# A change to a kernel

A Trainium2 kernel in raw Bass. Each change is traced through the code before it is run; then its result is given, and at the end why.

## The inputs

From the reference program:

~~~python
kernel_name = 'mk_xattn_ffn_d2_seqx_r8_3f48c3'
~~~

The reference program's inputs, by name, type and shape:

~~~text
x: float32 [16, 64, 512]
ctx_4096: float32 [16, 64, 512]
L0_ffn_U1: float32 [512, 128]
L0_ffn_V1: float32 [128, 2752]
L0_ffn_U2: float32 [1376, 128]
L0_ffn_V2: float32 [128, 512]
L0_ffn_b1: float32 [2752]
L0_ffn_b2: float32 [512]
L1_xattn_Wq: float32 [1536, 512]
L1_xattn_Wk: float32 [384, 512]
L1_xattn_Wv: float32 [384, 512]
L1_xattn_Wo: float32 [512, 1536]
L1_ffn_gate_w: float32 [16, 512]
L1_ffn_bias: float32 [16]
L1_ffn_Wg: float32 [16, 256, 512]
L1_ffn_Wu: float32 [16, 256, 512]
L1_ffn_Wd: float32 [16, 512, 256]
L1_ffn_Sg: float32 [256, 512]
L1_ffn_Su: float32 [256, 512]
L1_ffn_Sd: float32 [512, 256]
~~~

## The kernel

This version passes the check below. Parts that the changes do not touch are left out, as marked.

~~~python
from contextlib import ExitStack
import concourse.bass as bass
from concourse import mybir
F32 = mybir.dt.float32
I32 = mybir.dt.int32
U32 = mybir.dt.uint32
ALU = mybir.AluOpType
ACT = mybir.ActivationFunctionType
AX_X = mybir.AxisListType.X
P = 128
B, S, D = 16, 64, 512
T = B * S
J = T // P
KC = D // P
DH = 8
RANK, INTER = 128, 1376
NF = -(-INTER // P)
LASTF = INTER - (NF - 1) * P
G, HG, HD = 4, 4, 96
NQT = G * 3
E, I, TOPK = 16, 256, 4
EW = (KC + I // P) * D
TILES = T * TOPK // P + E - 1
RING = 4
EPS = 1e-5
SCALE = float(HD) ** -0.5
def build(nc, x_d, ctx_d, ctxT_d, cst_d, u1_d, v1_d, u2_d, v2_d, b1_d, b2_d,
          wq_d, wk_d, wv_d, wo_d, gw_d, gb_d, we_d, ws_d, free_d, out_d):
    z_d = nc.dram_tensor("z_rows", (T + P, D), F32, kind="Internal").ap()
    id_d = nc.dram_tensor("slots", (P, 2 * P), F32, kind="Internal").ap()
    with ExitStack() as stack:
        def sb(name, shape, dt=F32):
            return stack.enter_context(nc.sbuf_tensor(name, shape, dt))
        def sem(name):
            return stack.enter_context(nc.semaphore(name))
        xr = sb("xr", [P, J, D])
        cst = sb("cst", [P, 4 * P + 176])
        zT = sb("zT", [P, KC, T])
# ... lines 39 to 44 left out
        ident, blk8, tri, ones = (cst[:, i * P:(i + 1) * P] for i in range(4))
# ... lines 46 to 62 left out
        v2 = r3[:, 4672:5184]
# ... lines 64 to 74 left out
        oz = rq[:, 2560:3072]
# ... lines 76 to 87 left out
        zgT = rq[:, 3072:3584].rearrange("p (n i) -> p n i", n=2)
        yrow = rq[:, 3584:4608].rearrange("p (n d) -> p n d", n=2)
        kvm = sb("kvm", [P, 2, P])
        gw = sb("gw", [P, KC, E])
# ... lines 92 to 107 left out
        gsc = sb("gsc", [P, 4, E])
# ... lines 109 to 112 left out
        mask = sb("mask", [P, J, E])
        mcum = sb("mcum", [P, J + 1, E])
        pos = sb("pos", [P, E])
# ... lines 116 to 121 left out
        tb = sb("tb", [P, 12, E])
# ... lines 123 to 126 left out
        ids = sb("ids", [P, P + 1], I32)
        wts = sb("wts", [P, P + 1])
        gidx = sb("gidx", [P, 2], I32)
        sidx = sb("sidx", [P, 2], I32)
        ps = stack.enter_context(nc.psum_tensor("ps", [P, 8, 512], F32))
        s_cst = sem("identity_and_blocks_loaded")
        s_tables = sem("count_constants_loaded")
        s_c = [sem(f"context_rows_loaded{j}") for j in range(J)]
        s_x = [sem(f"x_rows_loaded{j}") for j in range(J)]
# ... lines 136 to 154 left out
        s_tr = sem("transposes_done")
        s_trc = sem("transposes_copied")
# ... lines 157 to 166 left out
        s_ptc = sem("rank_in_copied")
# ... lines 168 to 170 left out
        s_oz = sem("rank_out_done")
        s_ozc = sem("rank_out_copied")
        s_fo = sem("ffn_rows_done")
        s_x2 = sem("x2_done")
        s_q = sem("q_done")
        s_qca = sem("q_copied_act")
        s_qcv = sem("q_copied_dve")
# ... lines 178 to 183 left out
        s_op = sem("o_projection_done")
        s_x3 = sem("x3_done")
        s_zd = sem("z_rows_stored")
        s_g = sem("gate_logits_done")
        s_ge = sem("gate_exp_done")
        s_mk = sem("expert_mask_done")
        s_ps = sem("positions_done")
        s_tot = sem("expert_counts_done")
        s_free = sem("free_column_done")
        s_sl = sem("slots_done")
        s_sc = [sem(f"ids_scattered{k}") for k in range(TOPK)]
# ... lines 195 to 206 left out
        s_x4 = sem("x4_done")
# ... lines 208 to 228 left out
        lat_units = []
        for h in range(2):
            lat_units.append([("k", t, h, 1) for t in range(3)] + [("v", j, 1) for j in range(4 * h, 4 * h + 4)])
        prog = []
# ... lines 233 to 257 left out
                prog.append(("kv", fill.pop(0)))
            if 4 <= s:
                prog.append(("ln_t", 1, s - 4))
        for h in range(2):
            prog.append(("f_in", h))
            beside = {0: [(1, 6), (1, 7)], 1: [(2, j) for j in range(4)]}[h]
            for c in range(NF):
                prog.append(("f_gu", h, c))
# ... lines 266 to 272 left out
                    prog.append(("ln_z", *beside[i]))
                if c % 2 == 0 and 1 <= i <= len(beside):
                    prog.append(("ln_t", *beside[i - 1]))
            prog.append(("f_z", h, NF - 1))
            for j in range(4 * h, 4 * h + 4):
                prog.append(("f_out", j))
        for i, u in enumerate(lat_units[0]):
# ... lines 280 to 283 left out
                prog.append(("ln_z", 2, 4 + i))
            if 1 <= i < 5:
                prog.append(("ln_t", 2, 3 + i))
        for u in lat_units[1]:
            prog.append(("kv", u))
        for g in range(G):
            prog.append(("q", 0, g))
        NU = 2 * B
        for n in range(NU + 1):
            if n < NU:
                prog.append(("s", n))
            q, r = n // 8, n % 8
            if q < 3 and r % 2 == 0:
                prog.append(("q", q + 1, r // 2))
            for off, what in ((6, ("op0",)), (7, ("op1",)), (9, ("ln_stat", 3)), (10, ("ln_z", 3)),
                              (11, ("ln_t", 3)), (12, ("gate",)), (13, ("place",))):
                j, m = divmod(n - off, 4)
                if m == 0 and 0 <= j < J:
                    prog.append((*what, j))
            if 1 <= n <= NU:
                prog.append(("t", n - 1))
            if 2 <= n <= NU + 1:
                prog.append(("pv", n - 2))
            if n < NU:
                prog.append(("pn", n))
        prog += [("ln_stat", 3, J - 2), ("place", J - 3), ("sh_gu", 0), ("pv", NU - 1), ("ln_z", 3, J - 2), ("sh_t", 0),
                 ("op0", J - 1), ("op1", J - 1), ("ln_t", 3, J - 2), ("ln_stat", 3, J - 1), ("ln_z", 3, J - 1),
                 ("sh_gu", 1), ("gate", J - 2), ("ln_t", 3, J - 1), ("sh_d", 0), ("sh_t", 1), ("place", J - 2),
                 ("sh_gu", 2), ("gate", J - 1), ("sh_d", 1), ("sh_t", 2), ("sh_gu", 3), ("place", J - 1),
                 ("sh_d", 2), ("sh_t", 3), ("route", 0), ("sh_gu", 4), ("sh_d", 3), ("route", 1), ("sh_t", 4),
                 ("sh_gu", 5), ("sh_d", 4), ("route", 2), ("sh_t", 5), ("ids",), ("sh_gu", 6), ("sh_d", 5),
                 ("sh_t", 6), ("sh_gu", 7), ("sh_d", 6), ("sh_t", 7), ("sh_d", 7)]
        def order(kinds):
            return {step: i for i, step in enumerate(p for p in prog if p[0] in kinds)}
        TRN = order(("a_t", "ln_t", "t"))
        KVN = order(("kv",))
        LNN = order(("ln_z",))
        STN = order(("a_stat", "ln_stat"))
        block = stack.enter_context(nc.Block())
        def halves(unit):
            return slice(S * unit[-1], S * unit[-1] + S)
# ... lines 325 to 383 left out
        def _(pool):
            def link(ins, n=[0]):
                n[0] += 1
                ins.then_inc(chain_p, 1)
                pool.wait_ge(chain_p, n[0])
# ... lines 389 to 393 left out
            def root(col):
                stats[0] += 1
                pool.wait_ge(s_stat, stats[0])
                link(pool.tensor_scalar(ve[:, col:col + 1], mv[:, col, 1:2], EPS, None, ALU.add))
                pool.tensor_tensor(rstd[:, col:col + 1], ve[:, col:col + 1], half[:, :], ALU.pow).then_inc(s_rstd, 1)
# ... lines 399 to 433 left out
            def gather(i, par, wait_rows, n):
                col = pool.value_load(tab[0:1, bass.ds(i, 1)], min_val=0, max_val=P)
                if wait_rows is not None:
                    pool.wait_ge(s_tx, wait_rows)
                    pool.wait_ge(s_gx[par], n * 16)
                pool.tensor_copy(gidx[:, par:par + 1], ids[:, bass.ds(col, 1)]).then_inc(s_gi, 1)
                pool.wait_ge(s_gi, i + 1)
                pool.sem_inc(s_giw, 1)
                pool.indirect_dma_start(out=xrow[:, par, :], out_offset=None, in_=z_d,
                                        in_offset=bass.IndirectOffsetOnAxis(ap=gidx[:, par:par + 1], axis=0),
                                        ).then_inc(s_gx[par], 16)
            def add_rows(i, par):
                col = pool.value_load(tab[0:1, bass.ds(i, 1)], min_val=0, max_val=P)
                if not isinstance(i, int) or i:
                    pool.wait_ge(s_ys, 16 * i)
                pool.tensor_copy(sidx[:, par:par + 1], ids[:, bass.ds(col, 1)]).then_inc(s_si, 1)
                pool.wait_ge(s_si, i + 1)
                pool.wait_ge(s_yc, i + 1)
                pool.sem_inc(s_giw, 1)
                pool.indirect_dma_start(out=out_d, in_=yrow[:, par, :], in_offset=None,
                                        out_offset=bass.IndirectOffsetOnAxis(ap=sidx[:, par:par + 1], axis=0),
                                        compute_op=ALU.add).then_inc(s_ys, 16)
            gather(0, 0, None, 0)
            gather(1, 1, None, 0)
            pairs = pool.value_load(tab[0:1, 193:194], min_val=16, max_val=TILES // 2)
            last = pool.value_load(tab[0:1, 194:195], min_val=30, max_val=TILES - 3)
            gather(2, 0, 1, 1)
            gather(3, 1, 2, 1)
            pool.wait_ge(s_out, 16 * J)
            with pool.Fori(0, pairs - 1) as n:
                gather(2 * n + 4, 0, 2 * n + 3, n + 2)
                add_rows(2 * n, 0)
                gather(2 * n + 5, 1, 2 * n + 4, n + 2)
# ... lines 467 to 471 left out
        def _(act):
            act.dma_start(wv, wv_d.rearrange("p (k m) -> p k m", k=KC)).then_inc(s_wv, 16)
            for h in range(2):
                act.dma_start(ctxT[:, :, h * 256:(h + 1) * 256], ctxT_d[:, :, h * 256:(h + 1) * 256]).then_inc(s_ct[h], 16)
                if h == 0:
                    act.dma_start(wk, wk_d.rearrange("p (k m) -> p k m", k=KC)).then_inc(s_wk, 16)
            def copied(step, dst):
                n = TRN[step]
                act.wait_ge(s_tr, n + 1)
                act.copy(dst, ps[:, n % 2, :] if len(dst.shape) == 2 else
                         ps[:, n % 2, :].rearrange("p (k t) -> p k t", k=KC)).then_inc(s_trc, 1)
            def out_rows(j):
                act.wait_ge(s_x4, j + 1)
                act.dma_start(out_d[j * P:(j + 1) * P, :], xr[:, j, :]).then_inc(s_out, 16)
            for step in prog:
# ... lines 487 to 526 left out
                elif kind == "f_in":
                    h = step[1]
                    act.wait_ge(s_pt, h + 1)
                    act.copy(pT, ps[:, 7, :]).then_inc(s_ptc, 1)
                elif kind == "f_gu":
                    _, h, c = step
# ... lines 533 to 538 left out
                    act.wait_ge(s_gu, n + 1)
                    act.activation(hs[0:m, n % 2, :], ps[0:m, 2 + n % 2, :], ACT.Silu,
                                   bias=b1[0:m, c:c + 1]).then_inc(s_sil, 1)
                elif kind == "f_out" and step[1] % 4 == 0:
                    act.wait_ge(s_oz, step[1] // 4 + 1)
                    act.copy(oz, ps[:, 6, :]).then_inc(s_ozc, 1)
                elif kind == "q":
                    _, q, g = step
# ... lines 547 to 550 left out
                elif kind == "s":
                    n = step[1]
                    act.wait_ge(s_snm, n + 1)
                    if n >= 2:
                        act.wait_ge(s_tr, TRN[("t", n - 2)] + 1)
                    for u in range(4):
                        e = act.activation(prob[:, n % 2, u, :], ps[:, 2 + n % 2, u * P:(u + 1) * P], ACT.Exp,
# ... lines 558 to 564 left out
                    copied(step, probT[:, n % 2, :])
                elif kind == "gate":
                    j = step[1]
                    act.wait_ge(s_g, j + 1)
                    act.activation(gsc[:, 0, :], ps[:, 7, 0:E], ACT.Exp, scale=-1.0).then_inc(s_ge, 1)
                elif kind == "sh_gu":
                    j = step[1]
                    act.wait_ge(s_hg, j + 1)
                    act.activation(sg[:, j % 2, :], ps[:, 4 - 2 * (j % 2), 0:I], ACT.Silu).then_inc(s_hsil, 1)
                elif kind == "sh_t":
                    j = step[1]
                    act.wait_ge(s_ht, j + 1)
                    act.copy(zgT[:, j % 2, :], ps[:, 3, 0:I]).then_inc(s_htc, 1)
                elif kind == "ids":
                    act.wait_ge(s_idt, 1)
                    act.copy(ids[:, 0:P], ps[:, 0, 0:P])
                    act.copy(wts[:, 0:P], ps[:, 0, P:2 * P]).then_inc(s_ids, 1)
                elif kind == "sh_d" and step[1]:
                    out_rows(step[1] - 1)
            out_rows(J - 1)
            def x_copy(i, par):
                act.wait_ge(s_tx, i + 1)
                act.copy(xT[:, par, :], ps[:, par, :]).then_inc(s_txc, 1)
            def z_copy(i, par):
                act.wait_ge(s_tz, i + 1)
                act.copy(zgT[:, par, :], ps[:, 2 + par, 0:I]).then_inc(s_tzc, 1)
            def silu(i, par):
                act.wait_ge(s_eg, i + 1)
                act.activation(sg[:, par, :], ps[:, 4 + par, 0:I], ACT.Silu).then_inc(s_esil, 1)
            act.wait_ge(s_tabl, 1)
            pairs = act.value_load(tab[0:1, 193:194], min_val=16, max_val=TILES // 2)
            def act_step(i, par):
                x_copy(i + 1, 1 - par)
                if not isinstance(i, int) or i:
                    z_copy(i - 1, 1 - par)
                silu(i, par)
            x_copy(0, 0)
            for i in range(3):
                act_step(i, i % 2)
            with act.Fori(1, 2 * pairs - 2, 2) as n:
                act_step(n + 2, 1)
                act_step(n + 3, 0)
            z_copy(2 * pairs, 0)
        @block.vector
        def _(dve):
            count = [0]
            def link(ins):
                count[0] += 1
                ins.then_inc(chain_v, 1)
                dve.wait_ge(chain_v, count[0])
            def probs(n):
                dve.wait_ge(s_p, n + 1)
                link(dve.reciprocal(srs[:, n % 4, :], ssum[:, n % 4, :]))
                dve.tensor_tensor(prob[:, n % 2, :, :], prob[:, n % 2, :, :],
                                  srs[:, n % 4, :].rearrange("p (u a) -> p u a", a=1).to_broadcast((P, 4, P)),
                                  ALU.mult).then_inc(s_pn, 1)
            def pick(row, j, to):
                link(dve.tensor_tensor(ohs[:, :, :], onehot[:, j, :, :],
                                       row.rearrange("p (a e) -> p a e", a=1).to_broadcast((P, TOPK, E)), ALU.mult))
                link(dve.tensor_reduce(to, ohs[:, :, :], AX_X, ALU.add))
            nE, nt, used, endT, startT, ordi, ordx, aff, one, tmp = (tb[:, i, :] for i in range(10))
            def rows(a, n):
                return a.rearrange("p (a e) -> p a e", a=1).to_broadcast((P, n, E))
            def cols(a, n):
                return a.rearrange("p (n a) -> p n a", a=1).to_broadcast((P, n, E))
            def grid(i, n):
                return tt[:, i, 0:n * E].rearrange("p (n e) -> p n e", e=E)
            def route(part):
                if part == 0:
                    route_loads()
                elif part == 1:
                    route_tiles()
                else:
                    route_weights()
            def route_loads():
                dve.wait_ge(s_tot, 1)
                link(dve.tensor_copy(nE, ps[:, 7, 0:E]))
                link(dve.memset(one, 1.0))
                g8 = tt[:, 0, 0:E * 8].rearrange("p (e m) -> p e m", m=8)
                link(dve.tensor_tensor(g8, nE.rearrange("p (e a) -> p e a", a=1).to_broadcast((P, E, 8)),
                                       m128.rearrange("p (a m) -> p a m", a=1).to_broadcast((P, E, 8)), ALU.is_gt))
                link(dve.tensor_reduce(nt, g8, AX_X, ALU.add))
                link(dve.tensor_scalar(used, nt, 0.0, None, ALU.is_gt))
                link(dve.tensor_tensor_scan(endT, one, nt, 0.0, ALU.mult, ALU.add))
                link(dve.tensor_tensor_scan(ordi, one, used, 0.0, ALU.mult, ALU.add))
                link(dve.tensor_tensor(startT, endT, nt, ALU.subtract))
                link(dve.tensor_tensor(ordx, ordi, used, ALU.subtract))
                link(dve.tensor_tensor(aff, iota16x8, startT, ALU.subtract))
                link(dve.tensor_tensor(grid(0, E), rows(ordx, E), cols(iota16, E), ALU.is_equal))
                link(dve.tensor_tensor(grid(0, E), grid(0, E), rows(used, E), ALU.mult))
                link(dve.tensor_tensor(grid(0, E), grid(0, E), rows(iota16, E), ALU.mult))
                link(dve.tensor_reduce(tf[:, 144:160], grid(0, E), AX_X, ALU.add))
                link(dve.tensor_scalar(tmp, ordx, float(RING), None, ALU.add))
                link(dve.tensor_tensor(grid(1, E), rows(tmp, E), cols(iota16, E), ALU.is_equal))
                link(dve.tensor_tensor(tmp, endT, used, ALU.mult))
                link(dve.tensor_tensor(grid(1, E), grid(1, E), rows(tmp, E), ALU.mult))
                link(dve.tensor_reduce(tf[:, 160:176], grid(1, E), AX_X, ALU.add))
                link(dve.tensor_copy(tf[:, 176:192], ringo))
                link(dve.tensor_copy(tf[:, 192:193], ordi[:, E - 1:E]))
                link(dve.tensor_scalar(tt[:, 2, 0:24], even24, endT[:, E - 1:E], None, ALU.is_le))
                link(dve.tensor_reduce(tf[:, 193:194], tt[:, 2, 0:24], AX_X, ALU.add))
                link(dve.tensor_scalar(tf[:, 194:195], tf[:, 193:194], 2.0, -2.0, ALU.mult, ALU.add))
                dve.tensor_copy(tab[:, 144:195], tf[:, 144:195]).then_inc(s_tabl, 1)
            def route_tiles():
                link(dve.tensor_tensor(grid(0, 48), rows(startT, 48), cols(iota48, 48), ALU.is_le))
                link(dve.tensor_tensor(grid(1, 48), rows(endT, 48), cols(iota48, 48), ALU.is_gt))
                link(dve.tensor_tensor(grid(1, 48), grid(0, 48), grid(1, 48), ALU.mult))
                link(dve.tensor_tensor(grid(2, 48), rows(aff, 48), cols(iota48, 48), ALU.add))
                link(dve.tensor_tensor(grid(2, 48), grid(2, 48), grid(1, 48), ALU.mult))
                link(dve.tensor_reduce(tf[:, 0:48], grid(2, 48), AX_X, ALU.add))
                behind = grid(2, 3)[:, :, :].rearrange("p n e -> p (n e)")
                link(dve.tensor_scalar(behind, iota48, endT[:, E - 1:E], float(P), ALU.is_ge, ALU.mult))
                link(dve.tensor_tensor(tf[:, 0:48], tf[:, 0:48], behind, ALU.add))
                dve.tensor_copy(tab[:, 0:48], tf[:, 0:48]).then_inc(s_tabc, 1)
            def route_weights():
                link(dve.tensor_tensor(grid(0, 48), grid(0, 48), rows(used, 48), ALU.mult))
                link(dve.tensor_reduce(tf[:, 48:96], grid(0, 48), AX_X, ALU.add))
                load = tt[:, 1, 0:48]
                slots = tt[:, 2, 0:48]
                link(dve.tensor_scalar(load, tf[:, 48:96], -1.0, None, ALU.add))
                link(dve.tensor_copy(tf[:, 96:144], load))
                for full in range(RING, E, RING):
                    link(dve.tensor_scalar(slots, load, float(full), -float(RING), ALU.is_ge, ALU.mult))
                    link(dve.tensor_tensor(tf[:, 96:144], tf[:, 96:144], slots, ALU.add))
                link(dve.tensor_scalar(tf[:, 96:144], tf[:, 96:144], float(EW), None, ALU.mult))
                dve.tensor_copy(tab[:, 48:144], tf[:, 48:144]).then_inc(s_tab, 1)
            def stat(col, src):
                link(dve.bn_stats(st[:, col % 2, :], src))
                dve.bn_aggr(mv[:, col, :], st[:, col % 2, :]).then_inc(s_stat, 1)
            for step in prog:
# ... lines 695 to 746 left out
                elif kind == "f_gu":
# ... lines 748 to 753 left out
                    dve.scalar_tensor_tensor(ha[0:m, n % 2, :], ps[0:m, 4 + n % 2, :], b1[0:m, NF + c:NF + c + 1],
                                             hs[0:m, n % 2, :], ALU.add, ALU.mult).then_inc(s_act, 1)
                elif kind == "f_out":
                    j = step[1]
                    dve.wait_ge(s_xb, j + 1)
                    dve.wait_ge(s_fo, j + 1)
                    dve.tensor_tensor(xr[:, j, :], ps[:, 6 + (j + 1) % 2, :], xr[:, j, :], ALU.add).then_inc(s_x2, 1)
                elif kind == "q":
                    _, q, g = step
                    dve.wait_ge(s_q, 4 * q + g + 1)
# ... lines 764 to 793 left out
                elif kind == "op1":
                    j = step[1]
                    dve.wait_ge(s_op, j + 1)
                    dve.tensor_tensor(xr[:, j, :], ps[:, 7, :], xr[:, j, :], ALU.add).then_inc(s_x3, 1)
                elif kind == "gate":
                    j = step[1]
# ... lines 800 to 804 left out
                                             tokid[:, 0:J].rearrange("p (j a) -> p j a", a=1).to_broadcast((P, J, TOPK))))
                        link(dve.tensor_copy(ids[:, P:P + 1], tokid[:, J:J + 1]))
                        dve.memset(wts[:, P:P + 1], 0.0).then_inc(s_free, 1)
                    dve.wait_ge(s_ge, j + 1)
                    link(dve.tensor_scalar(gsc[:, 1, :], gsc[:, 0, :], 1.0, None, ALU.add))
                    link(dve.reciprocal(gsc[:, 2, :], gsc[:, 1, :]))
                    link(dve.tensor_tensor(gsc[:, 3, :], gsc[:, 2, :], gb[:, :], ALU.add))
# ... lines 812 to 818 left out
                    link(dve.tensor_reduce(mask[:, j, :], onehot[:, j, :, :].rearrange("p k e -> p e k"), AX_X, ALU.add))
                    dve.tensor_tensor(mcum[:, j + 1, :], mcum[:, j, :], mask[:, j, :], ALU.add).then_inc(s_mk, 1)
                    link(dve.tensor_reduce(wsum[:, :], top8[:, 0:TOPK], AX_X, ALU.add))
                    link(dve.tensor_scalar(wsum[:, :], wsum[:, :], 1e-20, None, ALU.add))
                    link(dve.reciprocal(wsum[:, :], wsum[:, :]))
                    link(dve.tensor_scalar(tokw[:, j, :, 1], top8[:, 0:TOPK], wsum[:, 0:1], None, ALU.mult))
                elif kind == "place":
                    j = step[1]
                    dve.wait_ge(s_ps, j + 1)
                    dve.wait_ge(s_mk, j + 1)
                    link(dve.tensor_copy(pos[:, :], ps[:, 7, 0:E]))
                    link(dve.tensor_tensor(slot[:, :], pos[:, :], iota16c, ALU.add))
                    pick(slot[:, :], j, slotf[:, :])
                    dve.tensor_copy(sloti[:, j, :], slotf[:, :]).then_inc(s_sl, 1)
                elif kind == "route":
                    route(step[1])
# ... lines 835 to 841 left out
                elif kind == "sh_d":
                    j = step[1]
                    dve.wait_ge(s_hd, j + 1)
                    dve.wait_ge(s_x3, j + 1)
                    dve.tensor_tensor(xr[:, j, :], ps[:, 5, :], xr[:, j, :], ALU.add).then_inc(s_x4, 1)
            def mul(i, par):
                dve.wait_ge(s_esil, i + 1)
                dve.tensor_tensor(zg[:, par, :], ps[:, 4 + par, I:2 * I], sg[:, par, :], ALU.mult).then_inc(s_ez, 1)
            def column(i):
                return dve.value_load(tab[0:1, bass.ds(i, 1)], min_val=0, max_val=P)
            def y_copy(i, par, added, col):
                dve.wait_ge(s_ed, i + 2)
                if added is not None:
                    dve.wait_ge(s_ys, 16 * added)
                dve.tensor_scalar(yrow[:, par, :], ps[:, 6 + par, :], wts[:, bass.ds(col, 1)], None,
                                  ALU.mult).then_inc(s_yc, 1)
            dve.wait_ge(s_tabl, 1)
            dve.wait_ge(s_ids, 1)
            pairs = dve.value_load(tab[0:1, 193:194], min_val=16, max_val=TILES // 2)
            mul(0, 0)
            mul(1, 1)
            y_copy(0, 0, None, column(0))
            mul(2, 0)
            with dve.Fori(1, 2 * pairs - 2, 2) as n:
                for i, par in ((n + 2, 1), (n + 3, 0)):
                    col = column(i - 2)
                    y_copy(i - 2, par, n - 1 if par else n, col)
# ... lines 869 to 874 left out
        def _(pe):
            pe.wait_ge(s_cst, 16)
            def tbank(step):
                n = TRN[step]
                if n >= 2:
                    pe.wait_ge(s_trc, n - 1)
                return ps[:, n % 2, :]
            def transposes(bank, src, n):
                for c in range(n):
                    mm = pe.transpose(bank[:, c * P:(c + 1) * P], src[:, c * P:(c + 1) * P], ident)
                return mm
            def normed(layer, j):
                pe.wait_ge(s_trc, TRN[("ln_t", layer, j)] + 1)
            def dense(out, lhs, rhs, n):
                for k in range(n):
                    mm = pe.matmul(out, lhs(k), rhs(k), start=(k == 0), stop=(k == n - 1))
                return mm
            for step in prog:
# ... lines 893 to 913 left out
                elif kind == "kv":
# ... lines 915 to 934 left out
                    else:
                        pe.wait_ge(s_wv, 16)
                        j = unit[1]
                        dense(ps[:, 6 + n % 2, 0:G * HD], lambda k: src[:, k, j * P:(j + 1) * P],
                              lambda k: wv[:, k, :], KC).then_inc(s_pr, 1)
                elif kind == "ln_t":
                    n = LNN[("ln_z", *step[1:])]
                    pe.wait_ge(s_z, n + 1)
                    transposes(tbank(step), zrow[:, n % 2, :], KC).then_inc(s_tr, 1)
                elif kind == "f_in":
                    h = step[1]
# ... lines 946 to 948 left out
                        pe.wait_ge(s_ffw, 6 * 16)
                        pe.wait_ge(s_prc, len(ctx_units))
                    else:
                        pe.wait_ge(s_x2, 4)
                    dense(ps[:, 7, :], lambda k: u1[:, k, :], lambda k: zT[:, k, h * 512:(h + 1) * 512], KC)\
                        .then_inc(s_pt, 1)
                elif kind == "f_gu":
                    _, h, c = step
                    n = h * NF + c
                    m = P if c < NF - 1 else LASTF
                    pe.wait_ge(s_ptc, h + 1)
                    if n == 0:
                        pe.wait_ge(s_kvm, J)
# ... lines 962 to 965 left out
                    pe.matmul(ps[0:m, 4 + n % 2, :], v1[:, INTER + c * P:INTER + c * P + m], pT,
                              start=True, stop=True).then_inc(s_gu, 1)
                elif kind == "f_z":
                    _, h, c = step
                    n = h * NF + c
                    m = P if c < NF - 1 else LASTF
                    pe.wait_ge(s_act, n + 1)
                    mm = pe.matmul(ps[:, 6, :], u2[0:m, c, :], ha[0:m, n % 2, :], start=(c == 0), stop=(c == NF - 1))
                    if c == NF - 1:
                        mm.then_inc(s_oz, 1)
                elif kind == "f_out":
                    j = step[1]
                    pe.wait_ge(s_ozc, j // 4 + 1)
                    if j % 4 >= 2:
                        pe.wait_ge(s_x2, j - 1)
                    pe.matmul(ps[:, 6 + (j + 1) % 2, :], oz[:, (j % 4) * P:(j % 4 + 1) * P], v2,
                              start=True, stop=True).then_inc(s_fo, 1)
                elif kind == "q":
                    _, q, g = step
                    n = 4 * q + g
                    if n == 0:
                        pe.wait_ge(s_wq, 16)
                        pe.wait_ge(s_act, 2 * NF)
                    else:
                        pe.wait_ge(s_qca, n)
# ... lines 991 to 1030 left out
                elif kind in ("op0", "op1"):
                    j = step[1]
                    if kind == "op0":
                        pe.wait_ge(s_oc, 4 * j + 4)
                        if j == 0:
                            pe.wait_ge(s_wo, 16)
                        else:
                            pe.wait_ge(s_x3, j)
                        if j >= 2:
                            pe.wait_ge(s_sl, j - 1)
                    for m in range(NQT // 2 * int(kind[2]), NQT // 2 * (int(kind[2]) + 1)):
                        mm = pe.matmul(ps[:, 7, :], oT[:, j % 2, m, :], wo[:, m, :], start=(m == 0), stop=(m == NQT - 1))
                    if kind == "op1":
                        mm.then_inc(s_op, 1)
                elif kind == "gate":
                    j = step[1]
                    normed(3, j)
                    pe.wait_ge(s_small, 32)
                    pe.wait_ge(s_x3, min(j + 2, J))
                    if j:
                        pe.wait_ge(s_sl, j)
                    dense(ps[:, 7, 0:E], lambda k: zT[:, k, j * P:(j + 1) * P], lambda k: gw[:, k, :], KC)\
                        .then_inc(s_g, 1)
                elif kind == "place":
                    j = step[1]
                    pe.wait_ge(s_mk, j + 1)
                    if j == 0:
                        pe.wait_ge(s_ms, 3)
                        pe.wait_ge(s_tables, 16)
                    pe.matmul(ps[:, 7, 0:E], tri, mask[:, j, :], start=True, stop=False)
                    pe.matmul(ps[:, 7, 0:E], ones, mcum[:, j, :], start=False, stop=True).then_inc(s_ps, 1)
                elif step == ("route", 0):
                    pe.wait_ge(s_sl, J)
                    pe.matmul(ps[:, 7, 0:E], ones, mcum[:, J, :], start=True, stop=True).then_inc(s_tot, 1)
                elif kind == "sh_gu":
                    j = step[1]
                    if j == 0:
                        pe.wait_ge(s_ws, 16)
                        pe.wait_ge(s_p, NU)
                        pe.wait_ge(s_qca, 4 * G)
                        pe.wait_ge(s_qcv, 4 * G)
# ... lines 1072 to 1074 left out
                    dense(ps[:, 4 - 2 * (j % 2), :], lambda k: zT[:, k, j * P:(j + 1) * P],
                          lambda k: wsh[:, k * D:(k + 1) * D], KC).then_inc(s_hg, 1)
                elif kind == "sh_t":
                    j = step[1]
# ... lines 1079 to 1082 left out
                elif kind == "sh_d":
                    j = step[1]
                    pe.wait_ge(s_htc, j + 1)
                    if j:
                        pe.wait_ge(s_x4, j)
                    dense(ps[:, 5, :], lambda c: zgT[:, j % 2, c * P:(c + 1) * P],
                          lambda c: wsh[:, (KC + c) * D:(KC + c + 1) * D], I // P).then_inc(s_hd, 1)
                elif kind == "ids":
                    pe.wait_ge(s_idl, 16)
                    pe.wait_ge(s_trc, len(TRN))
                    for c in range(2):
                        mm = pe.transpose(ps[:, 0, c * P:(c + 1) * P], idrow[:, :, c], ident)
                    mm.then_inc(s_idt, 1)
            def up(sem, value):
                if not isinstance(value, int) or value > 0:
                    pe.wait_ge(sem, value)
            def rows_in(i, par):
                pe.wait_ge(s_gx[par], i * 8 + (16 if par == 0 else 8))
                up(s_txc, i - 1)
                transposes(ps[:, par, :], xrow[:, par, :], KC).then_inc(s_tx, 1)
            def slot_of(i):
                return pe.value_load(tab[0:1, bass.ds(i + 96, 1)], min_val=0, max_val=(RING - 1) * EW)
            def load_of(i):
                return pe.value_load(tab[0:1, bass.ds(i + 48, 1)], min_val=1, max_val=E)
            def gate_up(i, par, load, at):
                pe.wait_ge(s_w, load)
                pe.wait_ge(s_txc, i + 1)
                up(s_ez, i - 1)
                dense(ps[:, 4 + par, :], lambda k: xT[:, par, k * P:(k + 1) * P],
                      lambda k: ering[:, bass.ds(at + k * D, D)], KC).then_inc(s_eg, 1)
            def act_in(i, par, copied):
                pe.wait_ge(s_ez, i + 1)
                up(s_tzc, copied)
                transposes(ps[:, 2 + par, :], zg[:, par, :], I // P).then_inc(s_tz, 1)
            def down(i, par, copied, at):
                pe.wait_ge(s_tzc, i + 1)
                up(s_yc, copied)
                dense(ps[:, 6 + par, :], lambda c: zgT[:, par, c * P:(c + 1) * P],
                      lambda c: ering[:, bass.ds(at + (KC + c) * D, D)], I // P).then_inc(s_ed, 1)
            def pe_step(i, par):
                later = not isinstance(i, int)
                if later or i >= 2:
                    old = slot_of(i - 2)
                load, at = load_of(i), slot_of(i)
                if later or i >= 2:
                    down(i - 2, par, i - 3, old)
                rows_in(i + 1, 1 - par)
                if later or i:
                    act_in(i - 1, 1 - par, i - 2)
                gate_up(i, par, load, at)
            pe.wait_ge(s_tabl, 1)
            pe.wait_ge(s_tab, 1)
            pe.wait_ge(s_ids, 1)
            pe.wait_ge(s_x4, J)
            pe.sem_inc(s_ed, 1)
            pairs = pe.value_load(tab[0:1, 193:194], min_val=16, max_val=TILES // 2)
            rows_in(0, 0)
            for i in range(3):
                pe_step(i, i % 2)
            with pe.Fori(1, 2 * pairs - 2, 2) as n:
                pe_step(n + 2, 1)
                pe_step(n + 3, 0)
            last = pe.value_load(tab[0:1, 194:195], min_val=30, max_val=TILES - 3)
# ... lines 1146 to 1149 left out
_INS = ["x", "ctx", "ctxT", "consts", "U1", "V1", "U2", "V2", "b1", "b2", "Wq", "Wk", "Wv", "Wo",
        "gate", "bias", "experts", "shared", "free_slots"]
def kernel(**inputs):
# ... lines 1153 to 1158 left out
    def chunks(w):
        n = w.shape[0] // P
        return np.ascontiguousarray(w.reshape(n, P, -1).transpose(1, 0, 2).reshape(P, -1))
    order = []
# ... lines 1163 to 1191 left out
    def expert(g, u, d):
        gu = np.concatenate([g.T.reshape(KC, P, I), u.T.reshape(KC, P, I)], axis=2)
        return np.concatenate([gu.transpose(1, 0, 2).reshape(P, -1), chunks(d.T)], axis=1)
# ... lines 1195 to 1209 left out
    for name in _INS:
        arr = np.ascontiguousarray(host[name])
        arrays[f"in_{name}"] = arr
        args.append(nc.dram_tensor(f"in_{name}", arr.shape, _mybir.dt.from_np(arr.dtype), kind="ExternalInput").ap())
    out = nc.dram_tensor("out", (T + P, D), F32, kind="ExternalOutput").ap()
# ... lines 1215 to 1218 left out
~~~

## The check

Each version is built for the chip and then run in the instruction-level simulator with its race detector on. The run must end, and the outputs must be finite and agree with the reference within bounds. A version can fail by a data race, a semaphore race, a deadlock, NaN or inf, wrong values, a read of memory that it has not written, or a refusal by the build. The simulator fills memory that was never written with NaN and refuses most reads of bytes that still belong to an earlier tile. The race detector takes semaphore waits and drains, with what follows from them, as order. Queue order serves between TensorE's matmuls and transposes, except in the row-tile case below; on another engine it does not order a compute instruction's write after an earlier compute instruction's read, whatever the distance. It also counts as data races, when nothing orders them, two engines on one PSUM bank and 32-partition quadrant, reads included; two matmuls from different row tiles of one tiling mode into one bank and quadrant; and two Pool instructions in which different Q7 cores both read or both write the same 16 partitions, the cores being counted from each operand's start partition. A wait on an engine's compute instruction covers its earlier compute instructions. Most reads of SBUF or PSUM bytes last written under another tensor's name are refused, padding included.

## Change 1, to the kernel above

~~~diff
--- before.py
+++ after.py
@@ -129,6 +129,7 @@
         gidx = sb("gidx", [P, 2], I32)
         sidx = sb("sidx", [P, 2], I32)
         ps = stack.enter_context(nc.psum_tensor("ps", [P, 8, 512], F32))
+        ps_gate, ps_pos, ps_tot = (ps[:, 5, 256 + E * i:256 + E * (i + 1)] for i in range(3))
         s_cst = sem("identity_and_blocks_loaded")
         s_tables = sem("count_constants_loaded")
         s_c = [sem(f"context_rows_loaded{j}") for j in range(J)]
@@ -258,8 +259,8 @@
                 prog.append(("kv", fill.pop(0)))
             if 4 <= s:
                 prog.append(("ln_t", 1, s - 4))
+        prog.append(("f_in", 0))
         for h in range(2):
-            prog.append(("f_in", h))
             beside = {0: [(1, 6), (1, 7)], 1: [(2, j) for j in range(4)]}[h]
             for c in range(NF):
                 prog.append(("f_gu", h, c))
@@ -273,7 +274,9 @@
                     prog.append(("ln_z", *beside[i]))
                 if c % 2 == 0 and 1 <= i <= len(beside):
                     prog.append(("ln_t", *beside[i - 1]))
-            prog.append(("f_z", h, NF - 1))
+            prog += [("f_z", h, NF - 1), ("f_oz", h)]
+            if h == 0:
+                prog.append(("f_in", 1))
             for j in range(4 * h, 4 * h + 4):
                 prog.append(("f_out", j))
         for i, u in enumerate(lat_units[0]):
@@ -284,34 +287,40 @@
                 prog.append(("ln_z", 2, 4 + i))
             if 1 <= i < 5:
                 prog.append(("ln_t", 2, 3 + i))
-        for u in lat_units[1]:
+        for i, u in enumerate(lat_units[1]):
             prog.append(("kv", u))
-        for g in range(G):
-            prog.append(("q", 0, g))
+            if i in (1, 3, 5, 6):
+                prog.append(("q", 0, (1, 3, 5, 6).index(i)))
         NU = 2 * B
+        WAY = {False: [(7, 0, "op0"), (9, 0, "op1"), (9, 1, "ln_stat"), (10, 1, "ln_z"), (11, 0, "ln_t"),
+                       (12, 1, "gate"), (13, 1, "place")],
+               True: [(6, 0, "op0"), (7, 0, "op1"), (7, 1, "ln_stat"), (8, 1, "ln_z"), (9, 0, "ln_t"),
+                      (9, 1, "gate"), (10, 1, "place")]}
+        def way(n, end):
+            for j in range(J):
+                for off, at, what in WAY[j >= 5]:
+                    if at == end and n == 4 * j + off:
+                        prog.append((what, 3, j) if what[:3] == "ln_" else (what, j))
         for n in range(NU + 1):
             if n < NU:
                 prog.append(("s", n))
             q, r = n // 8, n % 8
             if q < 3 and r % 2 == 0:
                 prog.append(("q", q + 1, r // 2))
-            for off, what in ((6, ("op0",)), (7, ("op1",)), (9, ("ln_stat", 3)), (10, ("ln_z", 3)),
-                              (11, ("ln_t", 3)), (12, ("gate",)), (13, ("place",))):
-                j, m = divmod(n - off, 4)
-                if m == 0 and 0 <= j < J:
-                    prog.append((*what, j))
+            way(n, 0)
             if 1 <= n <= NU:
                 prog.append(("t", n - 1))
             if 2 <= n <= NU + 1:
                 prog.append(("pv", n - 2))
             if n < NU:
                 prog.append(("pn", n))
-        prog += [("ln_stat", 3, J - 2), ("place", J - 3), ("sh_gu", 0), ("pv", NU - 1), ("ln_z", 3, J - 2), ("sh_t", 0),
-                 ("op0", J - 1), ("op1", J - 1), ("ln_t", 3, J - 2), ("ln_stat", 3, J - 1), ("ln_z", 3, J - 1),
-                 ("sh_gu", 1), ("gate", J - 2), ("ln_t", 3, J - 1), ("sh_d", 0), ("sh_t", 1), ("place", J - 2),
-                 ("sh_gu", 2), ("gate", J - 1), ("sh_d", 1), ("sh_t", 2), ("sh_gu", 3), ("place", J - 1),
-                 ("sh_d", 2), ("sh_t", 3), ("route", 0), ("sh_gu", 4), ("sh_d", 3), ("route", 1), ("sh_t", 4),
-                 ("sh_gu", 5), ("sh_d", 4), ("route", 2), ("sh_t", 5), ("ids",), ("sh_gu", 6), ("sh_d", 5),
+            way(n, 1)
+        prog += [("sh_gu", 0), ("pv", NU - 1), ("ln_t", 3, J - 2), ("op0", J - 1), ("op1", J - 1),
+                 ("ln_stat", 3, J - 1), ("gate", J - 2), ("sh_t", 0), ("ln_z", 3, J - 1), ("sh_gu", 1),
+                 ("ln_t", 3, J - 1), ("sh_d", 0), ("place", J - 2), ("sh_t", 1), ("gate", J - 1), ("sh_gu", 2),
+                 ("sh_d", 1), ("place", J - 1), ("sh_t", 2), ("route", 0), ("sh_gu", 3), ("sh_d", 2),
+                 ("route", 1), ("sh_t", 3), ("sh_gu", 4), ("sh_d", 3), ("route", 2), ("sh_t", 4),
+                 ("sh_gu", 5), ("sh_d", 4), ("sh_t", 5), ("ids",), ("sh_gu", 6), ("sh_d", 5),
                  ("sh_t", 6), ("sh_gu", 7), ("sh_d", 6), ("sh_t", 7), ("sh_d", 7)]
         def order(kinds):
             return {step: i for i, step in enumerate(p for p in prog if p[0] in kinds)}
@@ -460,7 +469,11 @@
             gather(2, 0, 1, 1)
             gather(3, 1, 2, 1)
             pool.wait_ge(s_out, 16 * J)
-            with pool.Fori(0, pairs - 1) as n:
+            gather(4, 0, 3, 2)
+            add_rows(0, 0)
+            gather(5, 1, 4, 2)
+            add_rows(1, 1)
+            with pool.Fori(1, pairs - 1) as n:
                 gather(2 * n + 4, 0, 2 * n + 3, n + 2)
                 add_rows(2 * n, 0)
                 gather(2 * n + 5, 1, 2 * n + 4, n + 2)
@@ -539,8 +552,8 @@
                     act.wait_ge(s_gu, n + 1)
                     act.activation(hs[0:m, n % 2, :], ps[0:m, 2 + n % 2, :], ACT.Silu,
                                    bias=b1[0:m, c:c + 1]).then_inc(s_sil, 1)
-                elif kind == "f_out" and step[1] % 4 == 0:
-                    act.wait_ge(s_oz, step[1] // 4 + 1)
+                elif kind == "f_oz":
+                    act.wait_ge(s_oz, step[1] + 1)
                     act.copy(oz, ps[:, 6, :]).then_inc(s_ozc, 1)
                 elif kind == "q":
                     _, q, g = step
@@ -566,7 +579,7 @@
                 elif kind == "gate":
                     j = step[1]
                     act.wait_ge(s_g, j + 1)
-                    act.activation(gsc[:, 0, :], ps[:, 7, 0:E], ACT.Exp, scale=-1.0).then_inc(s_ge, 1)
+                    act.activation(gsc[:, 0, :], ps_gate, ACT.Exp, scale=-1.0).then_inc(s_ge, 1)
                 elif kind == "sh_gu":
                     j = step[1]
                     act.wait_ge(s_hg, j + 1)
@@ -599,9 +612,9 @@
                     z_copy(i - 1, 1 - par)
                 silu(i, par)
             x_copy(0, 0)
-            for i in range(3):
+            for i in range(5):
                 act_step(i, i % 2)
-            with act.Fori(1, 2 * pairs - 2, 2) as n:
+            with act.Fori(3, 2 * pairs - 2, 2) as n:
                 act_step(n + 2, 1)
                 act_step(n + 3, 0)
             z_copy(2 * pairs, 0)
@@ -638,7 +651,7 @@
                     route_weights()
             def route_loads():
                 dve.wait_ge(s_tot, 1)
-                link(dve.tensor_copy(nE, ps[:, 7, 0:E]))
+                link(dve.tensor_copy(nE, ps_tot))
                 link(dve.memset(one, 1.0))
                 g8 = tt[:, 0, 0:E * 8].rearrange("p (e m) -> p e m", m=8)
                 link(dve.tensor_tensor(g8, nE.rearrange("p (e a) -> p e a", a=1).to_broadcast((P, E, 8)),
@@ -757,7 +770,7 @@
                     j = step[1]
                     dve.wait_ge(s_xb, j + 1)
                     dve.wait_ge(s_fo, j + 1)
-                    dve.tensor_tensor(xr[:, j, :], ps[:, 6 + (j + 1) % 2, :], xr[:, j, :], ALU.add).then_inc(s_x2, 1)
+                    dve.tensor_tensor(xr[:, j, :], ps[:, 6 + j % 2, :], xr[:, j, :], ALU.add).then_inc(s_x2, 1)
                 elif kind == "q":
                     _, q, g = step
                     dve.wait_ge(s_q, 4 * q + g + 1)
@@ -826,7 +839,7 @@
                     j = step[1]
                     dve.wait_ge(s_ps, j + 1)
                     dve.wait_ge(s_mk, j + 1)
-                    link(dve.tensor_copy(pos[:, :], ps[:, 7, 0:E]))
+                    link(dve.tensor_copy(pos[:, :], ps_pos))
                     link(dve.tensor_tensor(slot[:, :], pos[:, :], iota16c, ALU.add))
                     pick(slot[:, :], j, slotf[:, :])
                     dve.tensor_copy(sloti[:, j, :], slotf[:, :]).then_inc(s_sl, 1)
@@ -843,7 +856,7 @@
                     j = step[1]
                     dve.wait_ge(s_hd, j + 1)
                     dve.wait_ge(s_x3, j + 1)
-                    dve.tensor_tensor(xr[:, j, :], ps[:, 5, :], xr[:, j, :], ALU.add).then_inc(s_x4, 1)
+                    dve.tensor_tensor(xr[:, j, :], ps[:, 7, :], xr[:, j, :], ALU.add).then_inc(s_x4, 1)
             def mul(i, par):
                 dve.wait_ge(s_esil, i + 1)
                 dve.tensor_tensor(zg[:, par, :], ps[:, 4 + par, I:2 * I], sg[:, par, :], ALU.mult).then_inc(s_ez, 1)
@@ -858,11 +871,11 @@
             dve.wait_ge(s_tabl, 1)
             dve.wait_ge(s_ids, 1)
             pairs = dve.value_load(tab[0:1, 193:194], min_val=16, max_val=TILES // 2)
-            mul(0, 0)
-            mul(1, 1)
-            y_copy(0, 0, None, column(0))
-            mul(2, 0)
-            with dve.Fori(1, 2 * pairs - 2, 2) as n:
+            for i in range(5):
+                if i >= 2:
+                    y_copy(i - 2, i % 2, i - 3 if i > 3 else None, column(i - 2))
+                mul(i, i % 2)
+            with dve.Fori(3, 2 * pairs - 2, 2) as n:
                 for i, par in ((n + 2, 1), (n + 3, 0)):
                     col = column(i - 2)
                     y_copy(i - 2, par, n - 1 if par else n, col)
@@ -949,7 +962,7 @@
                         pe.wait_ge(s_ffw, 6 * 16)
                         pe.wait_ge(s_prc, len(ctx_units))
                     else:
-                        pe.wait_ge(s_x2, 4)
+                        pe.wait_ge(s_ptc, 1)
                     dense(ps[:, 7, :], lambda k: u1[:, k, :], lambda k: zT[:, k, h * 512:(h + 1) * 512], KC)\
                         .then_inc(s_pt, 1)
                 elif kind == "f_gu":
@@ -970,15 +983,19 @@
                     n = h * NF + c
                     m = P if c < NF - 1 else LASTF
                     pe.wait_ge(s_act, n + 1)
+                    if (h, c) == (1, 0):
+                        pe.wait_ge(s_x2, 3)
                     mm = pe.matmul(ps[:, 6, :], u2[0:m, c, :], ha[0:m, n % 2, :], start=(c == 0), stop=(c == NF - 1))
                     if c == NF - 1:
                         mm.then_inc(s_oz, 1)
                 elif kind == "f_out":
                     j = step[1]
                     pe.wait_ge(s_ozc, j // 4 + 1)
+                    if j == 1:
+                        pe.wait_ge(s_ptc, 2)
                     if j % 4 >= 2:
                         pe.wait_ge(s_x2, j - 1)
-                    pe.matmul(ps[:, 6 + (j + 1) % 2, :], oz[:, (j % 4) * P:(j % 4 + 1) * P], v2,
+                    pe.matmul(ps[:, 6 + j % 2, :], oz[:, (j % 4) * P:(j % 4 + 1) * P], v2,
                               start=True, stop=True).then_inc(s_fo, 1)
                 elif kind == "q":
                     _, q, g = step
@@ -1036,8 +1053,6 @@
                             pe.wait_ge(s_wo, 16)
                         else:
                             pe.wait_ge(s_x3, j)
-                        if j >= 2:
-                            pe.wait_ge(s_sl, j - 1)
                     for m in range(NQT // 2 * int(kind[2]), NQT // 2 * (int(kind[2]) + 1)):
                         mm = pe.matmul(ps[:, 7, :], oT[:, j % 2, m, :], wo[:, m, :], start=(m == 0), stop=(m == NQT - 1))
                     if kind == "op1":
@@ -1046,22 +1061,23 @@
                     j = step[1]
                     normed(3, j)
                     pe.wait_ge(s_small, 32)
-                    pe.wait_ge(s_x3, min(j + 2, J))
+                    if j:
+                        pe.wait_ge(s_ge, j)
+                    dense(ps_gate, lambda k: zT[:, k, j * P:(j + 1) * P], lambda k: gw[:, k, :], KC)\
+                        .then_inc(s_g, 1)
+                elif kind == "place":
+                    j = step[1]
+                    pe.wait_ge(s_mk, j + 1)
                     if j:
                         pe.wait_ge(s_sl, j)
-                    dense(ps[:, 7, 0:E], lambda k: zT[:, k, j * P:(j + 1) * P], lambda k: gw[:, k, :], KC)\
-                        .then_inc(s_g, 1)
-                elif kind == "place":
-                    j = step[1]
-                    pe.wait_ge(s_mk, j + 1)
                     if j == 0:
                         pe.wait_ge(s_ms, 3)
                         pe.wait_ge(s_tables, 16)
-                    pe.matmul(ps[:, 7, 0:E], tri, mask[:, j, :], start=True, stop=False)
-                    pe.matmul(ps[:, 7, 0:E], ones, mcum[:, j, :], start=False, stop=True).then_inc(s_ps, 1)
+                    pe.matmul(ps_pos, tri, mask[:, j, :], start=True, stop=False)
+                    pe.matmul(ps_pos, ones, mcum[:, j, :], start=False, stop=True).then_inc(s_ps, 1)
                 elif step == ("route", 0):
-                    pe.wait_ge(s_sl, J)
-                    pe.matmul(ps[:, 7, 0:E], ones, mcum[:, J, :], start=True, stop=True).then_inc(s_tot, 1)
+                    pe.wait_ge(s_mk, J)
+                    pe.matmul(ps_tot, ones, mcum[:, J, :], start=True, stop=True).then_inc(s_tot, 1)
                 elif kind == "sh_gu":
                     j = step[1]
                     if j == 0:
@@ -1083,9 +1099,10 @@
                 elif kind == "sh_d":
                     j = step[1]
                     pe.wait_ge(s_htc, j + 1)
+                    pe.wait_ge(s_x3, J)
                     if j:
                         pe.wait_ge(s_x4, j)
-                    dense(ps[:, 5, :], lambda c: zgT[:, j % 2, c * P:(c + 1) * P],
+                    dense(ps[:, 7, :], lambda c: zgT[:, j % 2, c * P:(c + 1) * P],
                           lambda c: wsh[:, (KC + c) * D:(KC + c + 1) * D], I // P).then_inc(s_hd, 1)
                 elif kind == "ids":
                     pe.wait_ge(s_idl, 16)
@@ -1137,9 +1154,9 @@
             pe.sem_inc(s_ed, 1)
             pairs = pe.value_load(tab[0:1, 193:194], min_val=16, max_val=TILES // 2)
             rows_in(0, 0)
-            for i in range(3):
+            for i in range(5):
                 pe_step(i, i % 2)
-            with pe.Fori(1, 2 * pairs - 2, 2) as n:
+            with pe.Fori(3, 2 * pairs - 2, 2) as n:
                 pe_step(n + 2, 1)
                 pe_step(n + 3, 0)
             last = pe.value_load(tab[0:1, 194:195], min_val=30, max_val=TILES - 3)
~~~

### Trace

1. The diff, in order.
 - New names `ps_gate`, `ps_pos`, `ps_tot`: bank 5, columns 256-271, 272-287, 288-303, on all 128 partitions.
 - `f_in` 1 moves behind `f_z` of h = 0; a new step `f_oz` carries the `oz` copy.
 - `q` 0 steps are put between the second `kv` units.
 - `WAY` and `way` set the order of op0, op1, ln, gate and place, with shorter offsets for j >= 5. The tail of `prog` is rewritten.
 - Pool peels one loop trip; ACT, DVE and PE peel five steps instead of three.
 - Gate, place and totals go from bank 7 to bank 5; `sh_d` goes from bank 5 to bank 7.
 - `f_out` swaps banks 6 and 7. Waits altered: `f_in` 1, `f_z` (1,0), `f_out` 1, op0, gate, place, route 0, `sh_d`.

2. FFN part. `f_in` 1 writes bank 7 after `pe.wait_ge(s_ptc, 1)`, so ACT has finished `pT` from bank 7. ACT overwrites `pT` only after `s_pt` reaches 2, which lies behind the `f_gu` matmuls of h = 0 on PE. `f_out` 0 writes bank 6 after `s_ozc` 1; `f_out` 1 writes bank 7 after `s_ptc` 2; `f_out` 2 (bank 6) waits `s_x2` 1 and `f_out` 3 (bank 7) waits `s_x2` 2. `f_z` (1,0) reuses bank 6 behind `s_x2` 3, the read of `f_out` 2. `f_out` 5 (bank 7) needs the DVE read of `f_out` 3: the waits on `s_act` for h = 1 lie after it in DVE order. ACT meets `f_oz` 0 before `f_in` 1 in the same order as PE, so no cycle forms here.

3. Peeled loops. DVE takes i = 2 with `y_copy(0, 0, None)`, i = 3 with `y_copy(1, 1, None)`, and i = 4 with `y_copy(2, 0, 1)`, which waits `s_ys` 16. The loop then starts at n = 3: `y_copy(3, 1, 2)` and `y_copy(4, 0, 3)`. This continues i - 3 without a gap. ACT and PE take 0 to 4 and then n + 2 = 5. Pool does trip 0 by hand, with `gather(4, 0, 3, 2)` equal to n = 0 of `n + 2` and `2 * n + 3`. The counts agree.

4. `sh_d` in bank 7. It now waits `s_x3` J, so the last DVE read of op1's bank is done, and `s_x4` j for its own earlier read. op0 waits `s_x3` j. With gate and place gone from bank 7, dropping op0's `s_sl` wait removes nothing that bank needs.

5. Bank 5 now holds three results that ACT and DVE read. Columns are disjoint, but the Trainium skill's PSUM page says two engines on one bank and quadrant collide even at disjoint columns. So what keeps PE's write of `ps_gate` off DVE's read `link(dve.tensor_copy(pos[:, :], ps_pos))`? The old gate had `pe.wait_ge(s_sl, j)`; the new gate has only `normed(3, j)`, `s_small` and `pe.wait_ge(s_ge, j)`.

6. Early blocks, j = 0 against j = 1. From `WAY[False]`: place 0 is at n = 13, end 1; `ln_stat` 1 is at n = 13, end 1, and comes after it because j is the outer loop. `ln_z` 1 is at 14, `ln_t` 1 at 15, gate 1 at 16. Gate 1 waits `s_trc` of `ln_t` 1, whose transposes wait `s_z`, which rests on the statistics that DVE makes after place 0. The read of `ps_pos` by place 0 is thus covered, without any `s_sl`. The same pattern holds for gates 2, 3 and 4.

7. The switch at j = 5. Block 4 uses the long offsets: gate 4 at 16 + 12 = 28, place 4 at 16 + 13 = 29, both end 1. Block 5 uses the short ones: `ln_stat` 5 at 20 + 7 = 27 end 1, `ln_z` 5 at 28 end 1, `ln_t` 5 at 29 end 0, gate 5 at 20 + 9 = 29 end 1. In `way(29, 1)`, j = 4 is visited first, so `prog` gets place 4 and then gate 5 at once. The statistics and `ln_z` of block 5 now lie before place 4.

8. Do gate 5's waits reach place 4's read by any route?
 - PE issues the two `ps_pos` matmuls of place 4, raising `s_ps` to 5, and goes to gate 5.
 - `s_trc` of `ln_t` 5: ACT's copy belongs to a step at end 0 of n = 29, ahead of place 4. It does not depend on `s_ps` 5.
 - `s_ge` 5: the Exp of gate 4, also before place 4.
 - `s_small` is a load.
 
 DVE's copy of `ps_pos` starts only after `dve.wait_ge(s_ps, j + 1)` with j = 4, so it lies after place 4's matmuls. Nothing gate 5 waits for comes after those matmuls on another engine. Hence `dense(ps_gate, ...)` with KC = 4 matmuls and the DVE read of bank 5 are unordered, on the same partitions. All the waits of PE's gate are printed, so no left-out line can order them.

9. Is place j itself safe against ACT's read of `ps_gate`? It waits `s_mk` j + 1, which DVE raises after `s_ge` j + 1. Closed by that wait; place also waits `s_sl` j.

10. The tail repeats the fault. `ln_stat` 7, `ln_z` 7 and `ln_t` 7 stand before place 6; after it come `sh_t` 1 and gate 7. Gate 7 waits `s_ge` 7 and `ln_t` 7, neither behind place 6's DVE read; `sh_t`'s waits are left out. Route 0 writes `ps_tot` behind `pe.wait_ge(s_mk, J)`, while DVE's place 7 comes after the gate 7 step that raises `s_mk` to 8. The former `s_sl` J would have covered it.

11. Other users of bank 5 during attention (`q`) are in left-out lines, so nothing is claimed of them.

12. Weighing: the rewritten FFN order, the peeled loops and bank 7 hold up. Gate 5 against place 4's copy has no ordering on any schedule, and gate 7 and route 0 look the same. The missing order is between PE writes and a DVE read in bank 5, a PSUM bank conflict. No deadlock comes from the removed waits. The forecast is a data race, first at gate 5.

Verdict before the run: it fails with a data race (chance of passing: 4 in 100).

### Result

The version failed with a data race.

~~~text
PsumBankConflict: PSUM bank conflict (core 0): DVE READ(ps) and the earlier PE WRITE(ps) both use PSUM bank 5, partitions 96-127, and nothing orders them: the earlier instruction is PE instruction #618 and engine DVE is only synchronized with PE instructions through #608.
Prior Instruction I-4372 :  PE Matmult out=[dt.float32@ps_set+2816:[[4096, 128], [1, 16]]] in=[dt.float32@gw_set+48:[[64, 128], [1, 16]], dt.float32@zT_set+3072:[[4096, 128], [1, 128]]] start_tensor_calc=False stop_tensor_calc=True tile_size=(128, 128) tile_position=(0, 0)  update:S[gate_logits_done]++1
Current Instruction I-2282 : DVE TensorCopy out=[dt.float32@rq_set+524992:[[8192, 32], [1024, 4], [1, 64]]] in=[dt.float32@ps_set+395776:[[4096, 32], [1, 256]]]  update:S[q_copied_dve]++1
~~~

## Trying a fix

The write is gate 0: `zT` offset 3072 is k = 3, j = 0, and it updates `gate_logits_done` as PE #618. The DVE read is a `q` copy; 395776 - 96 * 4096 = 2560 is bank 5, columns 0-255. `prog` puts ("q", 2, 2) and gate 0 at n = 12; #608 is likely that `q`'s last matmul. Moving `ps_gate` beside `q` set this off, the use step 11 left open. Gate j follows min(11 + 2j, 16) `q` steps and needs both copy counts. In return, `q` from 11 on follows (n - 9) // 2 places and needs `s_sl`; each place covers its gate's Exp. Steps 8 and 10 also found real faults: gate 5, gate 7 and route 0 need `s_sl`. PE waits cure all of these without moving the results again.

~~~diff
--- before.py
+++ after.py
@@ -1005,4 +1005,6 @@
                         pe.wait_ge(s_act, 2 * NF)
                     else:
+                        if n >= 11:
+                            pe.wait_ge(s_sl, (n - 9) // 2)
                         pe.wait_ge(s_qca, n)
                         pe.wait_ge(s_qcv, n)
@@ -1063,5 +1065,7 @@
                     pe.wait_ge(s_small, 32)
                     if j:
-                        pe.wait_ge(s_ge, j)
+                        pe.wait_ge(s_sl, j)
+                    pe.wait_ge(s_qca, min(11 + 2 * j, 4 * G))
+                    pe.wait_ge(s_qcv, min(11 + 2 * j, 4 * G))
                     dense(ps_gate, lambda k: zT[:, k, j * P:(j + 1) * P], lambda k: gw[:, k, :], KC)\
                         .then_inc(s_g, 1)
@@ -1077,5 +1081,5 @@
                     pe.matmul(ps_pos, ones, mcum[:, j, :], start=False, stop=True).then_inc(s_ps, 1)
                 elif step == ("route", 0):
-                    pe.wait_ge(s_mk, J)
+                    pe.wait_ge(s_sl, J)
                     pe.matmul(ps_tot, ones, mcum[:, J, :], start=True, stop=True).then_inc(s_tot, 1)
                 elif kind == "sh_gu":
~~~

Every printed gate, place and total in bank 5 now follows the earlier reads there, and later `q` writes follow the place copies. Each awaited step stands earlier in `prog`, so no cycle should form; the counts give 11, 13, 15, 16 for the gates and 1, 1, 2, 2, 3 for `q`. The risks are another user of bank 5 in left-out lines, and a later fault in the tail or the peeled loops that this stop hid. Passing is likelier than not. Chance of passing: 77 in 100.

The patched version passed the check.

The run confirms the patched waits of the three hunks together, not each alone; the patched version was not run on a chip. It cures the fault: PE waits for the `q` copies, and results stay in bank 5. Gate j again waits for place j - 1. "real faults: gate 5, gate 7 and route 0" overstates for gate 7 and route 0: `sh_t` 1 and `sh_t` 2 stand between, waits left out. That `q` lacked `s_sl` guesses at left-out lines; so does the need for `s_qca`, since the bank that ACT's `q` copy reads is not printed.

## Why change 1 failed

The rule is the message's and the PSUM page's: two engines on one bank and quadrant collide, disjoint columns included. In the passing kernel gate, place and totals used bank 7, and the next printed user of bank 5 after `q`, `sh_d`, came after `sh_gu` 0 with `pe.wait_ge(s_qcv, 4 * G)`. By that page an overlap on a chip raises `PSUM_COLLISION` and mostly gives the reader wrong data (not run).

The trace in hindsight. The outcome was reached by another pair than the one reported. Step 8 decided it, gate 5 against place 4's read; its printed waits do leave that pair unordered (not run, and ordered in the patched version by `s_sl`). Step 12's "first at gate 5" is false: the message names gate 0 against a `q` copy. Step 11 set the `q` users of bank 5 aside as left out, and the result settles that doubt. Step 10's "The tail repeats the fault" goes too far: on PE `sh_t` 1 stands between place 6 and gate 7, and `sh_t` 2 between place 7 and route 0. Their waits are left out, so neither claim is fully established.

To carry over. When small results move into a spare part of a PSUM bank, list every engine that still uses that bank and quadrant while they are live, and find the wait or drain that orders each one, directly or through other waits; disjoint columns do not separate them.
